# Rescheduling the GpSimd low-part subtractions (layer weights, W1, normalised activations) and the F3 slot within the FFN turn order

A Trainium2 kernel in raw Bass, reviewed for correctness before it was run.

## The reference

~~~python
import numpy as np
import jax
import jax.numpy as jnp
def _softmax(x, axis=-1):
    return jax.nn.softmax(x, axis=axis)
def _gelu(x):
    return jax.nn.gelu(x, approximate=True)
def _silu(x):
    return jax.nn.silu(x)
def _sigmoid(x):
    return jax.nn.sigmoid(x)
def _layernorm(x, axis=-1, eps=1e-05):
    m = jnp.mean(x, axis=axis, keepdims=True)
    v = jnp.var(x, axis=axis, keepdims=True)
    return (x - m) / jnp.sqrt(v + eps)
def _scatter_add(tgt, idx, src, axis=0):
    return tgt.at[idx].add(src)
def _segment_sum(src, seg, n):
    return jax.ops.segment_sum(src, seg, n)
kernel_name = 'mk_sandwich_d1_jaxref_r8_07be8e'
def setup_inputs(seed: int=0):
    np.random.seed(seed)
    _w = jnp.asarray
    def _L0_attn_setup():
        import jax, jax.numpy as jnp
        import numpy as np
        FEATURE_DIM = 16
        NUM_HEADS = 16
        HEAD_DIM = 64
        R2 = float(np.sqrt(2.0))
        RD = float(np.sqrt(FEATURE_DIM))
        RRD = float(np.sqrt(RD))
        RMS_EPS = 1e-05
        def taylor_exp(x):
            x2 = (x[..., :, None] * x[..., None, :]).reshape(*x.shape[:-1], FEATURE_DIM * FEATURE_DIM) / R2
            ones = jnp.ones_like(x[..., :1])
            return jnp.concatenate([ones, x / RRD, x2 / RD], axis=-1)
        def _reference_tuple_inner(hidden_states, Wq, Wk, Wv, Wo, g_weight):
            b, l, _ = hidden_states.shape
            q = (hidden_states @ Wq.T).reshape(b, l, NUM_HEADS, FEATURE_DIM).transpose(0, 2, 1, 3)
            k = (hidden_states @ Wk.T).reshape(b, l, NUM_HEADS, FEATURE_DIM).transpose(0, 2, 1, 3)
            v = (hidden_states @ Wv.T).reshape(b, l, NUM_HEADS, HEAD_DIM).transpose(0, 2, 1, 3)
            qf = taylor_exp(q)
            kf = taylor_exp(k)
            A_qk = jnp.einsum('bhnd,bhmd->bhnm', qf, kf)
            A_qk = jnp.tril(A_qk)
            y = jnp.einsum('bhnm,bhme->bhne', A_qk, v)
            kv_state = jnp.einsum('bhnd,bhnf->bhfd', kf, v)[:, :, None]
            rms = jax.lax.rsqrt(jnp.mean(y * y, axis=-1, keepdims=True) + RMS_EPS)
            y = y * rms * g_weight
            y = y.transpose(0, 2, 1, 3).reshape(b, l, NUM_HEADS * HEAD_DIM)
            out = y @ Wo.T
            return (out, kv_state)
        key = jax.random.key(seed)
        ks = jax.random.split(key, 5)
        b, l, d_model = (4, 256, 128)
        inp = {'hidden_states': jax.random.normal(ks[0], (b, l, d_model), dtype=jnp.float32), 'Wq': jax.random.normal(ks[1], (FEATURE_DIM * NUM_HEADS, d_model), dtype=jnp.float32) * 0.02, 'Wk': jax.random.normal(ks[2], (FEATURE_DIM * NUM_HEADS, d_model), dtype=jnp.float32) * 0.02, 'Wv': jax.random.normal(ks[3], (NUM_HEADS * HEAD_DIM, d_model), dtype=jnp.float32) * 0.02, 'Wo': jax.random.normal(ks[4], (d_model, NUM_HEADS * HEAD_DIM), dtype=jnp.float32) * 0.02, 'g_weight': jnp.ones((HEAD_DIM,), dtype=jnp.float32)}
        return inp
    _L0_attn_in = _L0_attn_setup()
    def _L0_ffn_setup():
        import jax, jax.numpy as jnp
        import numpy as np
        DIM = 128
        DEPTH = 6
        HEADS = 16
        DIM_HEAD = 64
        WINDOW = 32
        INNER = HEADS * DIM_HEAD
        DIM_INNER = int(DIM * 4 * 2 / 3)
        QK_SCALE = 8.0
        def shift_tokens(t):
            a, s = jnp.split(t, 2, -1)
            s = jnp.pad(s, ((0, 0), (1, 0), (0, 0)))[:, :-1]
            return jnp.concatenate([a, s], -1)
        def l2norm(t):
            return t / jnp.maximum(jnp.linalg.norm(t, axis=-1, keepdims=True), 1e-12)
        def rotate_half(x):
            x1, x2 = jnp.split(x, 2, -1)
            return jnp.concatenate([-x2, x1], -1)
        def rotary_tables(n):
            half = jnp.arange(0, DIM_HEAD, 2, dtype=jnp.float32)
            inv_freq = 1.0 / 10000.0 ** (half / DIM_HEAD)
            t = jnp.arange(n, dtype=jnp.float32)
            freqs = t[:, None] * inv_freq[None, :]
            freqs = jnp.concatenate([freqs, freqs], -1)
            base_scale = (half + 0.4 * DIM_HEAD) / (1.4 * DIM_HEAD)
            power = (t - n // 2) / (WINDOW // 2)
            scale = base_scale[None, :] ** power[:, None]
            scale = jnp.concatenate([scale, scale], -1)
            return (freqs, scale)
        def local_attention(q, k, v):
            b, h, n, d = q.shape
            w = WINDOW
            nw = n // w
            bq = q.reshape(b, h, nw, w, d)
            bk = k.reshape(b, h, nw, w, d)
            bv = v.reshape(b, h, nw, w, d)
            def look(t):
                p = jnp.pad(t, ((0, 0), (0, 0), (1, 0), (0, 0), (0, 0)))
                return jnp.concatenate([p[:, :, :nw], p[:, :, 1:]], axis=3)
            bk2, bv2 = (look(bk), look(bv))
            seq = jnp.arange(n).reshape(nw, w)
            seq_p = jnp.pad(seq, ((1, 0), (0, 0)), constant_values=-1)
            jt = jnp.concatenate([seq_p[:nw], seq_p[1:]], axis=1)
            it = seq[:, :, None]
            jb = jt[:, None, :]
            mask = (it < jb) | (it > jb + w) | (jb == -1)
            sim = jnp.einsum('bhwie,bhwje->bhwij', bq, bk2) * QK_SCALE
            sim = jnp.where(mask, -jnp.finfo(sim.dtype).max, sim)
            attn = jax.nn.softmax(sim, -1)
            out = jnp.einsum('bhwij,bhwje->bhwie', attn, bv2)
            return out.reshape(b, h, n, d)
        def attn_layer(x, Wqkv, qs, ksc, Wo):
            b, n, _ = x.shape
            qkv = x @ Wqkv
            q, k, v = jnp.split(qkv, 3, -1)
            sh = lambda t: t.reshape(b, n, HEADS, DIM_HEAD).transpose(0, 2, 1, 3)
            q, k, v = (sh(q), sh(k), sh(v))
            q = l2norm(q) * qs
            k = l2norm(k) * ksc
            freqs, scale = rotary_tables(n)
            cos, sin = (jnp.cos(freqs), jnp.sin(freqs))
            q = q * cos * scale + rotate_half(q) * sin * scale
            inv = 1.0 / scale
            k = k * cos * inv + rotate_half(k) * sin * inv
            out = local_attention(q, k, v)
            out = out.transpose(0, 2, 1, 3).reshape(b, n, INNER)
            return out @ Wo
        def ffn_layer(x, g, bln, W1, b1, W2, b2):
            mu = x.mean(-1, keepdims=True)
            var = ((x - mu) ** 2).mean(-1, keepdims=True)
            xn = (x - mu) / jnp.sqrt(var + 1e-05) * g + bln
            hg = xn @ W1 + b1
            a, gate = jnp.split(hg, 2, -1)
            return a * jax.nn.gelu(gate, approximate=False) @ W2 + b2
        key = jax.random.key(seed)
        ks = jax.random.split(key, 8)
        B, N = (2, 256)
        init = lambda k, shape: jax.random.normal(k, shape, jnp.float32) * 0.02
        return {'x': jax.random.normal(ks[0], (B, N, DIM), jnp.float32), 'Wqkv': init(ks[1], (DEPTH, DIM, 3 * INNER)), 'q_scale': jnp.ones((DEPTH, DIM_HEAD), jnp.float32), 'k_scale': jnp.ones((DEPTH, DIM_HEAD), jnp.float32), 'Wo': init(ks[2], (DEPTH, INNER, DIM)), 'ln_g': jnp.ones((DEPTH, DIM), jnp.float32), 'ln_b': jnp.zeros((DEPTH, DIM), jnp.float32), 'W1': init(ks[3], (DEPTH, DIM, 2 * DIM_INNER)), 'b1': jnp.zeros((DEPTH, 2 * DIM_INNER), jnp.float32), 'W2': init(ks[4], (DEPTH, DIM_INNER, DIM)), 'b2': jnp.zeros((DEPTH, DIM), jnp.float32)}
    _L0_ffn_in = _L0_ffn_setup()
    _d = {'L0_attn_hidden_states': _L0_attn_in['hidden_states'], 'L0_attn_Wq': _L0_attn_in['Wq'], 'L0_attn_Wk': _L0_attn_in['Wk'], 'L0_attn_Wv': _L0_attn_in['Wv'], 'L0_attn_Wo': _L0_attn_in['Wo'], 'L0_attn_g_weight': _L0_attn_in['g_weight'], 'L0_ffn_Wqkv': _L0_ffn_in['Wqkv'], 'L0_ffn_q_scale': _L0_ffn_in['q_scale'], 'L0_ffn_k_scale': _L0_ffn_in['k_scale'], 'L0_ffn_Wo': _L0_ffn_in['Wo'], 'L0_ffn_ln_g': _L0_ffn_in['ln_g'], 'L0_ffn_ln_b': _L0_ffn_in['ln_b'], 'L0_ffn_W1': _L0_ffn_in['W1'], 'L0_ffn_b1': _L0_ffn_in['b1'], 'L0_ffn_W2': _L0_ffn_in['W2'], 'L0_ffn_b2': _L0_ffn_in['b2']}
    _x0 = _d['L0_attn_hidden_states']
    _d['L0_attn_hidden_states'] = jax.random.normal(jax.random.fold_in(jax.random.key(seed), 1), (8, 512, 128), dtype=_x0.dtype)
    del _x0
    return _d
def reference(L0_attn_hidden_states, L0_attn_Wq, L0_attn_Wk, L0_attn_Wv, L0_attn_Wo, L0_attn_g_weight, L0_ffn_Wqkv, L0_ffn_q_scale, L0_ffn_k_scale, L0_ffn_Wo, L0_ffn_ln_g, L0_ffn_ln_b, L0_ffn_W1, L0_ffn_b1, L0_ffn_W2, L0_ffn_b2):
    def _L0_attn_ref(hidden_states, Wq, Wk, Wv, Wo, g_weight):
        import jax, jax.numpy as jnp
        import numpy as np
        FEATURE_DIM = 16
        NUM_HEADS = 16
        HEAD_DIM = 64
        R2 = float(np.sqrt(2.0))
        RD = float(np.sqrt(FEATURE_DIM))
        RRD = float(np.sqrt(RD))
        RMS_EPS = 1e-05
        def taylor_exp(x):
            x2 = (x[..., :, None] * x[..., None, :]).reshape(*x.shape[:-1], FEATURE_DIM * FEATURE_DIM) / R2
            ones = jnp.ones_like(x[..., :1])
            return jnp.concatenate([ones, x / RRD, x2 / RD], axis=-1)
        def _reference_tuple_inner(hidden_states, Wq, Wk, Wv, Wo, g_weight):
            b, l, _ = hidden_states.shape
            q = (hidden_states @ Wq.T).reshape(b, l, NUM_HEADS, FEATURE_DIM).transpose(0, 2, 1, 3)
            k = (hidden_states @ Wk.T).reshape(b, l, NUM_HEADS, FEATURE_DIM).transpose(0, 2, 1, 3)
            v = (hidden_states @ Wv.T).reshape(b, l, NUM_HEADS, HEAD_DIM).transpose(0, 2, 1, 3)
            qf = taylor_exp(q)
            kf = taylor_exp(k)
            A_qk = jnp.einsum('bhnd,bhmd->bhnm', qf, kf)
            A_qk = jnp.tril(A_qk)
            y = jnp.einsum('bhnm,bhme->bhne', A_qk, v)
            kv_state = jnp.einsum('bhnd,bhnf->bhfd', kf, v)[:, :, None]
            rms = jax.lax.rsqrt(jnp.mean(y * y, axis=-1, keepdims=True) + RMS_EPS)
            y = y * rms * g_weight
            y = y.transpose(0, 2, 1, 3).reshape(b, l, NUM_HEADS * HEAD_DIM)
            out = y @ Wo.T
            return (out, kv_state)
        return _reference_tuple_inner(hidden_states, Wq, Wk, Wv, Wo, g_weight)[0]
    def _L0_ffn_ref(x, Wqkv, q_scale, k_scale, Wo, ln_g, ln_b, W1, b1, W2, b2):
        import jax, jax.numpy as jnp
        import numpy as np
        DIM = 128
        DEPTH = 6
        HEADS = 16
        DIM_HEAD = 64
        WINDOW = 32
        INNER = HEADS * DIM_HEAD
        DIM_INNER = int(DIM * 4 * 2 / 3)
        QK_SCALE = 8.0
        def shift_tokens(t):
            a, s = jnp.split(t, 2, -1)
            s = jnp.pad(s, ((0, 0), (1, 0), (0, 0)))[:, :-1]
            return jnp.concatenate([a, s], -1)
        def l2norm(t):
            return t / jnp.maximum(jnp.linalg.norm(t, axis=-1, keepdims=True), 1e-12)
        def rotate_half(x):
            x1, x2 = jnp.split(x, 2, -1)
            return jnp.concatenate([-x2, x1], -1)
        def rotary_tables(n):
            half = jnp.arange(0, DIM_HEAD, 2, dtype=jnp.float32)
            inv_freq = 1.0 / 10000.0 ** (half / DIM_HEAD)
            t = jnp.arange(n, dtype=jnp.float32)
            freqs = t[:, None] * inv_freq[None, :]
            freqs = jnp.concatenate([freqs, freqs], -1)
            base_scale = (half + 0.4 * DIM_HEAD) / (1.4 * DIM_HEAD)
            power = (t - n // 2) / (WINDOW // 2)
            scale = base_scale[None, :] ** power[:, None]
            scale = jnp.concatenate([scale, scale], -1)
            return (freqs, scale)
        def local_attention(q, k, v):
            b, h, n, d = q.shape
            w = WINDOW
            nw = n // w
            bq = q.reshape(b, h, nw, w, d)
            bk = k.reshape(b, h, nw, w, d)
            bv = v.reshape(b, h, nw, w, d)
            def look(t):
                p = jnp.pad(t, ((0, 0), (0, 0), (1, 0), (0, 0), (0, 0)))
                return jnp.concatenate([p[:, :, :nw], p[:, :, 1:]], axis=3)
            bk2, bv2 = (look(bk), look(bv))
            seq = jnp.arange(n).reshape(nw, w)
            seq_p = jnp.pad(seq, ((1, 0), (0, 0)), constant_values=-1)
            jt = jnp.concatenate([seq_p[:nw], seq_p[1:]], axis=1)
            it = seq[:, :, None]
            jb = jt[:, None, :]
            mask = (it < jb) | (it > jb + w) | (jb == -1)
            sim = jnp.einsum('bhwie,bhwje->bhwij', bq, bk2) * QK_SCALE
            sim = jnp.where(mask, -jnp.finfo(sim.dtype).max, sim)
            attn = jax.nn.softmax(sim, -1)
            out = jnp.einsum('bhwij,bhwje->bhwie', attn, bv2)
            return out.reshape(b, h, n, d)
        def attn_layer(x, Wqkv, qs, ksc, Wo):
            b, n, _ = x.shape
            qkv = x @ Wqkv
            q, k, v = jnp.split(qkv, 3, -1)
            sh = lambda t: t.reshape(b, n, HEADS, DIM_HEAD).transpose(0, 2, 1, 3)
            q, k, v = (sh(q), sh(k), sh(v))
            q = l2norm(q) * qs
            k = l2norm(k) * ksc
            freqs, scale = rotary_tables(n)
            cos, sin = (jnp.cos(freqs), jnp.sin(freqs))
            q = q * cos * scale + rotate_half(q) * sin * scale
            inv = 1.0 / scale
            k = k * cos * inv + rotate_half(k) * sin * inv
            out = local_attention(q, k, v)
            out = out.transpose(0, 2, 1, 3).reshape(b, n, INNER)
            return out @ Wo
        def ffn_layer(x, g, bln, W1, b1, W2, b2):
            mu = x.mean(-1, keepdims=True)
            var = ((x - mu) ** 2).mean(-1, keepdims=True)
            xn = (x - mu) / jnp.sqrt(var + 1e-05) * g + bln
            hg = xn @ W1 + b1
            a, gate = jnp.split(hg, 2, -1)
            return a * jax.nn.gelu(gate, approximate=False) @ W2 + b2
        for i in range(DEPTH):
            x = attn_layer(shift_tokens(x), Wqkv[i], q_scale[i], k_scale[i], Wo[i]) + x
            x = ffn_layer(shift_tokens(x), ln_g[i], ln_b[i], W1[i], b1[i], W2[i], b2[i]) + x
        return x
    x = L0_attn_hidden_states
    x = x + _layernorm(_L0_attn_ref(_layernorm(x, axis=-1), L0_attn_Wq, L0_attn_Wk, L0_attn_Wv, L0_attn_Wo, L0_attn_g_weight), axis=-1)
    x = x + _layernorm(_L0_ffn_ref(_layernorm(x, axis=-1), L0_ffn_Wqkv, L0_ffn_q_scale, L0_ffn_k_scale, L0_ffn_Wo, L0_ffn_ln_g, L0_ffn_ln_b, L0_ffn_W1, L0_ffn_b1, L0_ffn_W2, L0_ffn_b2), axis=-1)
    return x
_drawn_inputs = setup_inputs
def setup_inputs(seed=0):
    import zlib
    import numpy as np
    out = dict(_drawn_inputs(seed))
    spreads = {'L0_attn_g_weight': (1.0, 0.2),
     'L0_ffn_q_scale': (1.0, 0.6),
     'L0_ffn_k_scale': (1.0, 0.6),
     'L0_ffn_ln_g': (1.0, 0.6),
     'L0_ffn_ln_b': (0.0, 0.8),
     'L0_ffn_b1': (0.0, 0.8),
     'L0_ffn_b2': (0.0, 0.338)}
    factors = {'L0_ffn_W1': 4.556, 'L0_ffn_W2': 4.467}
    for name, (base, spread) in spreads.items():
        noise = np.random.default_rng([zlib.crc32(name.encode()), seed]).standard_normal(out[name].shape)
        drawn = base * np.exp(spread * noise) if base else spread * noise
        out[name] = jnp.asarray(drawn.astype(out[name].dtype))
    for name, factor in factors.items():
        out[name] = (out[name] * factor).astype(out[name].dtype)
    return out
~~~

## The kernel before

This version passed the check below.

Parts that the change does not touch are left out, as marked.

~~~python
from contextlib import ExitStack
import numpy as np
import concourse.bass as bass
from concourse import mybir
F32 = mybir.dt.float32
F32R = mybir.dt.float32r
BF16 = mybir.dt.bfloat16
ACT = mybir.ActivationFunctionType
ALU = mybir.AluOpType
AX_X = mybir.AxisListType.X
NB, L, D = 8, 512, 128
DEPTH = 6
F1 = 341
FP = [(0, 128), (128, 128), (256, 85)]
EPS = 1e-5
NEG = -1.0e30
NS = 8 * NB * DEPTH
PARTS = [(0,), (1,), (2, 3)]
TWIN = np.arange(64) // 2 + 32 * (np.arange(64) % 2)
CONST = {}
CONST_COLS = 0
for _n, _w in (("ident", 128), ("cm", 128), ("om", 1), ("tri", 128), ("hsel", 64), ("hilo", 3), ("tsel", 256),
# ... lines 23 to 26 left out
KEPT = CONST["bsel"][0]
STAGED = {n: CONST[n][0] - KEPT for n in ("bsel", "mask")}
def constants():
# ... lines 30 to 53 left out
    part("mask")[:] = np.tile(m, (1, 8))
# ... lines 55 to 71 left out
class Order:
# ... lines 73 to 75 left out
    def put(self, stage, *key, banks=()):
        n = self.count.get(stage, 0) + 1
        self.count[stage] = self.rank[stage, key] = n
        self.line.append((stage, key))
        for i, (at, by, of, last) in enumerate(banks):
            if at is None:
                at = self.ring.pop(0)
                self.ring.append(at)
            self.hold(at, stage, key, i)
            self.busy[at] = (by, of * (n - 1) + last)
        return n
    def hold(self, at, stage, key, i):
        self.bank[stage, key, i] = at
        self.free[stage, key, i] = self.busy.get(at)
    def keep(self, at, by, value):
        self.busy[at] = (by, value)
# ... lines 92 to 106 left out
def norm_stages(o, kind, b):
# ... lines 108 to 113 left out
    rel = {"in": "in_dve", "mid": "mid_dve", "x": "xa_dve", "end": "end_dve"}[kind]
    per = 2 if kind == "x" else 1
    o.put("N4", kind, b, banks=[(None, rel, 1, 1)])
    o.keep(o.bank["N4", (kind, b), 0], rel, per * (b + 1))
def order():
    o = Order()
    o.ring = [6, 7]
    def norm(kind, b):
        rel, per = {"in": ("in_dve", 1), "mid": ("mid_dve", 1), "x": ("xa_dve", 2)}[kind]
        return [lambda: o.put("N1", kind, b, banks=[(None, "n1_act", 2, 2)]),
                lambda: (o.put("N2", kind, b, banks=[(None, "n2_dve", 1, 1)]), o.put("N3", kind, b)),
                lambda: (o.put("N4", kind, b, banks=[(None, rel, 1, 1)]), o.keep(o.bank["N4", (kind, b), 0], rel, per * (b + 1)))]
    def batch(b):
        at = {}
        def do(t, f, *a, **kw):
            at.setdefault(24 * b + t, []).append(lambda: f(*a, **kw))
        do(-36, o.put, "AL", b, banks=[(None, "al_act", 1, 1)])
        for t, f in zip((-34, -32, -30), norm("in", b)):
# ... lines 132 to 141 left out
        do(25, o.put, "AR", b, 1)
        do(25, o.put, "AI1", b)
        do(26, o.put, "AI2", b)
        do(28, o.put, "AI3", b)
        for hp in range(8):
            do(29 + hp // 2, o.put, "AM", b, hp, banks=[(None, "am_dve", 1, 1)])
            do(31 + hp // 2, o.put, "AO", b, hp)
        mid, x = norm("mid", b), norm("x", b)
        do(36, mid[0])
        do(38, mid[1])
        do(40, mid[2])
        do(40, o.put, "AZ", b)
        do(43, x[0])
        do(45, x[1])
        do(47, x[2])
        do(47, o.put, "AW", b)
        return at
    plans = [batch(b) for b in range(NB)]
    for t in range(-36, 24 * NB + 24):
        if 0 <= t + 1 < 24 * NB:
            o.put("AS", t + 1)
        for plan in plans:
            for f in plan.get(t, ()):
                f()
        if 0 <= t < 24 * NB:
            o.put("AY", t)
            if t % 3 == 2:
                o.put("AE", t // 24, t % 24 // 3)
    o.ring, o.busy = [5, 6, 7], {}
    def group(st, i, by, value):
        at = o.ring.pop(0)
        o.ring.append(at)
        o.hold(at, st, (i,), 0)
        o.busy[at] = (by, value)
        o.put(st, i)
    def fill(u, k):
        if not 0 <= u < NB * DEPTH:
            return
        if k == 3:
            group("WO", u, "wo_dve", 2 * u + 2)
        elif k == 4:
            group("F1", u, "f1_act", 2 * u + 2)
        elif k == 5:
            group("F2", u, "f2_dve", 4 * u + 1)
            o.put("F2n", u)
        elif k == 6:
            group("F3", u, "f3_dve", u + 1)
        elif k == 8:
            group("F5", u, "f5_dve", 2 * u + 2)
    def feed(u, i):
        group("F4g", 3 * u + i, "f4_act", 3 * u + i + 1)
        group("F4a", 3 * u + i, "f4_dve", 3 * u + i + 1)
    turn = {}
    def do(n, f, *a):
        turn.setdefault(n, []).append(lambda: f(*a))
    for l in range(DEPTH):
        first = 64 * l
        at = [first - 13 + c for c in range(8)] + [first - 5, first - 4, first - 1, first]
        if l == 0:
            at = [-8, -8, -8, -7, -7, -6, -6, -5, -5, -4, -4, -3]
        for c in range(3):
            do(at[0] - 2 if l else -9, o.put, "LW", 12 * l + c)
        for c in range(12):
            do(at[c], o.put, "WC", 12 * l + c)
            if c < 9:
                do(at[c], o.put, "LW", 12 * l + c + 3)
        do(first + 1, o.put, "L1", l)
        do(first + 3, group, "WB", l, "wb_dve", l + 1)
        do(first + 9, o.put, "W1", l)
        do(first + 4 if l else -9, o.put, "LO", l)
        do(first + 9 if l else -9, o.put, "L2", l)
    for u in range(NB * DEPTH):
        do(8 * u - 9, o.put, "XS", u)
    vp = {7: (1, 0), 0: (0, 1), 1: (0, 2), 2: (0, 3), 3: (0, 4), 4: (0, 5), 5: (0, 6), 6: (0, 7)}
    for n in range(-9, NS + 9):
        u, k, m, p = n // 8, n % 8, n // 2, (n - 3) // 2
        even = n % 2 == 0
        scores, values = 0 <= m < NS // 2, 0 <= p < NS // 2
        ss = 0 <= n + 7 < NS
        for f in turn.get(n, ()):
            f()
        late = k == 7 and 0 <= u - 1 < NB * DEPTH
        if even and scores:
            o.put("S1", m)
        if late:
            o.put("TB", u - 1, 0)
            feed(u - 1, 0)
        if even and values:
            o.put("PV", p, 2)
        if ss:
            o.put("SS", 2 * n + 14)
            o.put("SS", 2 * n + 15)
        if not even and values:
            o.put("PV", p, 0)
        if n % 4 == 0 and 0 <= n + 4 < NS:
            o.put("NM1", (n + 4) // 4)
        if n % 4 == 1 and 0 <= n + 3 < NS:
            group("RQ", (n + 3) // 4, "rq_act", (n + 3) // 4 + 1)
        if 0 <= n + 3 < NS:
            o.put("RB", n + 3)
        if 0 <= n + 2 < NS:
            o.put("PR", n + 2)
        if even and scores:
            o.put("S3", m, 0)
        if not even and scores:
            o.put("NP", m)
        if late:
            feed(u - 1, 1)
        v, j = vp[k]
        if 0 <= u + v < NB * DEPTH:
            group("VP", 8 * (u + v) + j, "vp_act", 8 * (u + v) + j + 1)
        if 0 <= n + 8 < NS:
            group("PJ", 2 * n + 16, "pj_dve", 2 * n + 17)
        if values:
            o.put("PV", p, 3 if even else 1)
            if even:
                o.put("PVn", p)
        if even and scores:
            o.put("S3", m, 1)
        if n % 4 == 0 and 0 <= n + 4 < NS:
            o.put("NM2", (n + 4) // 4)
        if late:
            feed(u - 1, 2)
            o.put("TB", u - 1, 1)
        if 0 <= n + 8 < NS:
            group("PJ", 2 * n + 17, "pj_dve", 2 * n + 18)
        if scores:
            o.put("SU" if even else "TT", m)
        if ss:
            o.put("AD", 2 * n + 14)
            o.put("AD", 2 * n + 15)
        fill(u - 1, k)
        if k == 0:
            fill(u - 2, 8)
    def final(b):
        o.put("E1", b)
        yield
        yield from norm_stages(o, "end", b)
        o.put("E2", b)
        yield
        o.put("E3", b, banks=[(None, "e3_act", 1, 1)])
        yield
    for b in range(0, NB, 2):
        turns(final(b), final(b + 1))
    return o
def build(nc, xin, cst, awq, awk, awv, awo, wqkv, wo, w1, w2, vec, out):
    o = order()
    no = o.no
    with ExitStack() as ctx:
        def sb(name, shape, dt=F32, c=ctx):
            return c.enter_context(nc.sbuf_tensor(name, shape, dt))
        x1d = nc.dram_tensor("x1_scratch", (128, NB, L), F32, kind="Internal").ap()
        rootd = nc.dram_tensor("root_scratch", (2, 16, L), F32, kind="Internal").ap()
        PS = ctx.enter_context(nc.psum_tensor("PS", [128, 8, 512], F32))
        bank = [PS[:, i, :] for i in range(8)]
        X = sb("X", [128, NB, L + 1])
        C = sb("C", [128, KEPT])
        VEC = sb("VEC", [128, DEPTH, 16])
        identb = sb("identb", [128, 128], BF16)
        maskb = sb("maskb", [128, 512], BF16)
        N = [sb(f"N{i}", [128, 4, 4]) for i in range(3)]
        with ExitStack() as ca:
            WH = sb("WH", [128, 3072], F32R, ca)
            WL = sb("WL", [128, 3072], F32R, ca)
            WOA = sb("WOA", [128, 8, 128], F32, ca)
            V = sb("VA", [128, 4, 1024], F32, ca)
            AO = [sb(f"AO{i}", [128, 8, L], F32, ca) for i in range(2)]
            bselr = sb("bselr", [128, 1024], F32R, ca)
            cumt = [sb(f"cumt{i}", [128, 32], F32, ca) for i in range(2)]
            CS = [sb(f"CS{i}", [128, 4], F32, ca) for i in range(2)]
            XR = [sb(f"XR{i}", [128, L], F32, ca) for i in range(4)]
            T = [sb(f"T{i}", [128, L], F32, ca) for i in range(14)]
            SQ = [sb(f"sq{i}", [128, L], F32, ca) for i in range(5)]
            R = [sb(f"R{i}", [128, L], F32R, ca) for i in range(2)]
            XP = [(sb(f"XH{i}", [128, L], F32R, ca), sb(f"XL{i}", [128, L], F32R, ca)) for i in range(2)]
            P = [sb(f"PA{i}", [128, 2, L], F32, ca) for i in range(3)]
            QA = sb("QA", [128, 6, L], F32R, ca)
            KA = sb("KA", [128, 6, L], F32R, ca)
        LH = sb("LH", [128, 3072], F32R)
        LL = sb("LL", [128, 3072], F32R)
        WS = sb("WS", [128, 3, 256])
        W1s = WS[:, :, :].rearrange("p a c -> p (a c)")[:, 0:2 * F1]
        LO = sb("LO", [128, 8, 128])
# ... lines 325 to 327 left out
        LX = [(sb(f"LXH{i}", [128, L], F32R), sb(f"LXL{i}", [128, L], F32R)) for i in range(2)]
        BI = [sb(f"BI{i}", [128, 8]) for i in range(2)]
        Q = sb("Q", [128, 8, L])
        K = sb("K", [128, 8, L])
        VV = sb("VV", [128, 4, 1024])
        AOT = sb("AOT", [128, 8, L])
        TPB = sb("TPB", [128, 5, 2, L])
        TR = [sb(f"TR{i}", [128, 2, L]) for i in range(2)]
        TP = [TPB[:, i, :, :] for i in range(4)]
        SX = [sb(f"SX{i}", [128, L]) for i in range(3)]
        SC = sb("SC", [128, 16, 2, 32])
        PP = [sb(f"PP{i}", [128, 2, 16, 32]) for i in range(2)]
        PX = sb("PX", [128, 16, 32])
        MX = sb("MX", [128, 16])
        BQ = [sb(f"BQ{i}", [128, 16]) for i in range(2)]
        RQ = [sb(f"RQ{i}", [128, 2, 16]) for i in range(2)]
        SM = sb("SM", [128, 16])
        RC = [sb(f"RC{i}", [128, 16]) for i in range(2)]
        NV = sb("NV", [128, 3, 128])
        RB = [sb(f"RB{i}", [128, L]) for i in range(2)]
        XCH = sb("XCH", [128, L], F32R)
        XCL = sb("XCL", [128, L], F32R)
        H = [sb(f"H{i}", [128, L]) for i in range(3)]
        VAR = sb("VAR", [128, 4, 4])
# ... lines 352 to 358 left out
        class Sems(dict):
            def __missing__(self, n):
                self[n] = ctx.enter_context(nc.semaphore(n))
                return self[n]
        sem = Sems()
        class Waits:
            def __init__(self, e):
                self.e, self.seen = e, {}
            def wait_ge(self, name, value):
                if self.seen.get(name, 0) < value:
                    self.seen[name] = value
                    self.e.wait_ge(sem[name], value)
# ... lines 371 to 374 left out
        def nxc(kind, b):
            return TP[2 + b % 2][:, 0, :] if kind == "end" else T[{"in": 3, "mid": 4, "x": 5}[kind]][:, :]
        def nsq(kind, b):
            return SX[b % 2] if kind == "end" else SQ[0]
        def free(on, stage, key, i=0):
            f = o.free[stage, key, i]
            if f:
                on.wait_ge(f[0], f[1])
        def lb(u):
            return u // NB, u % NB
        def rq(m):
            return RQ[m // 2 % 2][:, m % 2, :]
        def xready(u):
            l, b = lb(u)
            return ("f5_dve", 2 * (u - NB) + 2) if l else ("xa_dve", 16)
        def sync_program(e):
            on = Waits(e)
# ... lines 392 to 399 left out
            for st, key in o.line:
# ... lines 401 to 410 left out
                elif st == "E1":
                    b, = key
                    on.wait_ge(f"x1_out{b}", 16)
                    if b > 1:
                        on.wait_ge("e3_pe", b - 1)
                    else:
                        on.wait_ge("ad_pool", o.count["AD"])
                    e.dma_start(TP[b % 2][:, 1, :], x1d[:, b, :]).then_inc(sem[f"x1_in{b % 2}"], 16)
                elif st == "E3":
                    b, = key
                    on.wait_ge("e3_act", b + 1)
                    e.dma_start(out[b].rearrange("(a p) d -> p a d", p=128),
                                TP[b % 2][:, 0, :].rearrange("p (a d) -> p a d", a=4)).then_inc(sem[f"y_out{b}"], 16)
                elif st == "PJ" and key[0] % 2:
                    n = key[0] // 2
                    if n > 1:
# ... lines 427 to 448 left out
                elif st == "TT":
# ... lines 450 to 455 left out
                    e.dma_start(z[96:128, 1, :, :].rearrange("p (x c) a -> p x c a", c=4)[:, :, 0:3, :],
                                a[0:32, :, :].rearrange("p (x c) a -> p x c a", c=4)[:, :, 1:4, :]).then_inc(sem[f"px_in{m % 2}"], 16)
            for b in range(NB):
                on.wait_ge(f"y_out{b}", 16)
                on.wait_ge(f"x1_out{b}", 16)
        def tensor_program(e):
# ... lines 462 to 472 left out
            for st, key in o.line:
# ... lines 474 to 481 left out
                elif st == "N1":
                    kind, b = key
                    src = TP[b % 2][:, 0, :] if kind == "end" else (T[6] if kind == "mid" else XR[b % 4])
                    if kind == "in":
                        on.wait_ge("al_act", b + 1)
                    elif kind == "mid":
                        on.wait_ge("ao_act", b + 1)
                    elif kind == "x":
                        on.wait_ge("az_pool", b + 1)
                    else:
                        on.wait_ge("e1_act", 2 * no("E1", b))
                    free(on, st, key)
# ... lines 494 to 506 left out
                elif st == "AQ":
# ... lines 508 to 514 left out
                    c = slice(1024 * n + 128 * hp, 1024 * n + 128 * hp + 128)
                    mm3(bk(st, key)[:, :], WH[:, c], WL[:, c], xh[:, :], xl[:, :]).then_inc(sem["aq_pe"], 1)
                elif st == "AV":
                    b, i, n = key
# ... lines 519 to 525 left out
                    k = slice(128 * i, 128 * i + 128)
                    mm3(bk(st, key)[:, :], xh[:, k], xl[:, k], WH[:, c], WL[:, c]).then_inc(sem["av_pe"], 1)
                elif st == "AC":
                    b, = key
# ... lines 530 to 535 left out
                    for hp in range(8):
                        c = slice(2048 + 128 * hp, 2176 + 128 * hp)
                        mm(g[:, 4 * hp:4 * hp + 4], WH[:, c].bitcast(F32), CS[b % 2][:, :], hp == 0, False, skip_group_check=True)
                        p = mm(g[:, 4 * hp:4 * hp + 4], WL[:, c].bitcast(F32), CS[b % 2][:, :], False, hp == 7, skip_group_check=True)
                    p.then_inc(sem["ac_pe"], 1)
                elif st == "AS":
# ... lines 542 to 568 left out
                elif st == "AR":
                    b, k = key
                    on.wait_ge("ae_act", 8 * b + 4 * k + 4)
                    if k == 0 and b:
                        on.wait_ge("ao_act", b)
                    for c in range(4):
# ... lines 575 to 606 left out
                elif st == "PJ":
                    i, = key
                    u, hp, w = i // 16, i // 2 % 8, i % 2
                    xh, xl = LX[u % 2]
                    on.wait_ge("wc_pool", 12 * (u // NB) + hp + 1)
                    on.wait_ge("xs_pool", u + 1)
                    free(on, st, key)
                    c = slice(1024 * w + 128 * hp, 1024 * w + 128 * hp + 128)
                    mm3(bk(st, key)[:, :], LH[:, c], LL[:, c], xh[:, :], xl[:, :]).then_inc(sem["pj_pe"], 1)
                elif st == "SS":
                    i, = key
                    if i % 8 == 0 and i:
                        on.wait_ge("nm_dve", 4 * (i // 8) - 3)
                    on.wait_ge("pj_act", i + 1)
# ... lines 621 to 625 left out
                elif st == "VP":
                    j, = key
                    u, hf, c = j // 8, j // 4 % 2, j % 4
                    xh, xl = LX[u % 2]
                    on.wait_ge("wc_pool", 12 * (u // NB) + 10 + 2 * hf)
                    on.wait_ge("xs_pool", u + 1)
                    free(on, st, key)
                    t, w = slice(128 * c, 128 * c + 128), slice(2048 + 512 * hf, 2560 + 512 * hf)
                    mm3(bk(st, key)[:, :], xh[:, t], xl[:, t], LH[:, w], LL[:, w]).then_inc(sem["vp_pe"], 1)
                elif st == "S1":
# ... lines 636 to 641 left out
                    for hp in range(2 * m % 8, 2 * m % 8 + 2):
                        for c in range(4):
                            for r in range(4):
                                j = 4 * c + r
                                first = 0 if j else 32
                                at = 256 * (hp % 2) + 64 * c
                                for s in range(2):
                                    p = mm(bank[s][32 * r:32 * r + 32, at + first:at + 64],
                                           Q[64 * s:64 * s + 64, hp, 32 * j:32 * j + 32],
                                           K[64 * s:64 * s + 64, hp, 32 * j - 32 + first:32 * j + 32], False,
                                           hp % 2 == 1 and j > 11, skip_group_check=True)
                    p.then_inc(sem["s1_pe"], 1)
                elif st == "RQ":
# ... lines 655 to 658 left out
                elif st == "PV":
                    p, rho = key
                    u, half = p // 4, p % 4 // 2
                    if rho == 0:
# ... lines 663 to 665 left out
                        if p:
                            on.wait_ge("pv_act", p)
                    else:
                        on.wait_ge("pv_pe", 4 * p + rho)
                    for c in range(4):
                        for x in range(2):
                            for s in range(2):
# ... lines 673 to 676 left out
                                y = mm(bank[2 + x][64 * s:64 * s + 64, 32 * j:32 * j + 32 * w],
                                       VV[32 * r:32 * r + 32, c, 64 * h:64 * h + 64],
                                       PP[p % 2][32 * r:32 * r + 32, 0:w, 8 * s + 4 * x + c, :],
                                       rho == 0 and c == 0, rho == 3 and c == 3, skip_group_check=True)
                    y.then_inc(sem["pv_pe"], 1)
                elif st == "WO":
# ... lines 683 to 696 left out
                elif st == "F2":
# ... lines 698 to 702 left out
                    p.then_inc(sem["f2_pe"], 1)
                elif st == "F3":
                    u, = key
                    on.wait_ge("f2_dve", 4 * u + 4)
# ... lines 707 to 725 left out
        def vector_program(e):
# ... lines 727 to 754 left out
            for n in range(6):
                src = AOf[:, 512 * n:512 * n + 512]
                c = slice(512 * n, 512 * n + 512)
                on.wait_ge("aw_act", n + 1)
                e.tensor_tensor(WL[:, c], src, WH[:, c].bitcast(F32), ALU.subtract).then_inc(sem["aw_dve"], 1)
            tb = CONST["tab"][0]
            for st, key in o.line:
# ... lines 762 to 806 left out
                elif st == "AE":
# ... lines 808 to 810 left out
                    if b > 1:
                        on.wait_ge("ao_pe", b - 1)
                    else:
                        on.wait_ge("aw_dve", 6)
                    on.wait_ge("ay_pe", 24 * b + 3 * hp + 3)
# ... lines 816 to 927 left out
                elif st == "F2n":
# ... lines 929 to 935 left out
                    e.scalar_tensor_tensor(y, t, 1.5, x, ALU.add, ALU.mult).then_inc(sem["f2_dve"], 1)
                elif st == "F3":
                    u, = key
                    on.wait_ge("f1_act", 2 * u + 2)
                    on.wait_ge("f3_pe", u + 1)
                    e.tensor_tensor(H[2][:, :], H[1][:, :], bk(st, key)[:, :], ALU.mult).then_inc(sem["f3_dve"], 1)
                elif st == "F4a":
                    u, i = key[0] // 3, key[0] % 3
                    l, n = u // NB, FP[i][1]
                    on.wait_ge("f4_act", key[0] + 1)
                    on.wait_ge("f4_pe", 2 * key[0] + 2)
# ... lines 947 to 956 left out
        def scalar_program(e):
# ... lines 958 to 965 left out
            for n in range(6):
                if n < 4:
                    on.wait_ge("rep_pool", 3 * (n // 2) + 3)
                    src = AOf[:, 512 * n:512 * n + 512]
                else:
                    on.wait_ge("awv_in", 16)
                    src = AOf[:, 512 * n:512 * n + 512]
                e.copy(WH[:, 512 * n:512 * n + 512], src).then_inc(sem["aw_act"], 1)
            for st, key in o.line:
                if st == "LW":
                    i, = key
                    l, c = i // 12, i % 12
                    if i == 0:
                        on.wait_ge("xa_dve", 16)
                        for b in range(NB):
                            on.wait_ge(f"x1_out{b}", 16)
                    elif c < 3:
                        on.wait_ge("w1_pool", l)
                    else:
                        on.wait_ge("wc_pool", i - 2)
                    if c < 8:
                        src = wqkv[l][:, 0:2048].rearrange("p (w c) -> p w c", w=2)[:, :, 128 * c:128 * c + 128]
                        dst = WS[:, i % 3, :].rearrange("p (w c) -> p w c", w=2)
                    else:
                        src, dst = wqkv[l][:, 256 * c:256 * c + 256], WS[:, i % 3, :]
                    e.dma_start(dst, src).then_inc(sem[f"ws_in{i % 3}"], 16)
# ... lines 992 to 995 left out
                elif st == "LO":
                    l, = key
                    if l:
                        on.wait_ge("wo_pe", 8 * l)
                    else:
                        on.wait_ge("xa_dve", 16)
                    e.dma_start(LO[:, :, :], wo[l].rearrange("(c p) d -> p c d", p=128)).then_inc(sem["wo_in"], 16)
                elif st == "L2":
                    l, = key
                    if l:
                        on.wait_ge("f5_pe", 8 * l)
                    else:
                        on.wait_ge("xa_dve", 16)
                    for i, (at, n) in enumerate(FP):
                        e.dma_start(W2[0:n, i, :], w2[l, at:at + n, :]).then_inc(sem["w2_in"], 16)
                elif st == "WC":
                    i, = key
                    l, c = i // 12, i % 12
                    if l:
                        if c < 8:
                            on.wait_ge("pj_pe", 128 * l - 14 + 2 * c)
                        else:
                            on.wait_ge("vp_pe", 64 * l - 4 * (c < 10))
                    on.wait_ge(f"ws_in{i % 3}", 16 * (i // 3) + 16)
                    if c < 8:
                        dst = LH[:, 0:2048].rearrange("p (w c) -> p w c", w=2)[:, :, 128 * c:128 * c + 128]
                        src = WS[:, i % 3, :].rearrange("p (w c) -> p w c", w=2)
                    else:
                        dst, src = LH[:, 256 * c:256 * c + 256], WS[:, i % 3, :]
                    e.copy(dst, src).then_inc(sem["wc_act"], 1)
                elif st == "W1":
                    l, = key
                    if l:
# ... lines 1029 to 1031 left out
                elif st == "XS":
# ... lines 1033 to 1036 left out
                    on.wait_ge(*xready(u))
                    e.copy(LX[u % 2][0][:, :], X[:, u % NB, 0:L]).then_inc(sem["xs_act"], 1)
                elif st == "F3":
                    u, = key
                    if u:
                        on.wait_ge("f4_pe", 6 * u)
                    on.wait_ge("f3_dve", u + 1)
                    e.copy(XCH[:, :], H[2][:, :]).then_inc(sem["xc_act"], 1)
                elif st == "AL":
# ... lines 1046 to 1051 left out
                elif st == "N1":
                    kind, b = key
                    r = no(st, *key)
                    if kind == "end" and b < 2:
                        on.wait_ge("ss_pe", o.count["SS"])
                    elif r > 1:
                        on.wait_ge("n2_pe", r - 1 if kind != "end" else no("N2", "end", b - 2))
                    on.wait_ge("n1_pe", r)
                    e.activation(nsq(kind, b)[:, :], bk(st, key)[:, :], ACT.Square).then_inc(sem["n1_act"], 1)
                    if kind == "in" and b:
                        on.wait_ge("ax_pool", b)
                        on.wait_ge("cs_dve", 3 * b)
                    elif kind == "mid" and b:
                        on.wait_ge("mid_dve", b)
                    elif kind == "x" and b:
                        on.wait_ge("xa_dve", 2 * b)
                    elif kind == "end" and b > 1:
                        on.wait_ge("e2_pool", b - 1)
                    e.copy(nxc(kind, b), bk(st, key)[:, :]).then_inc(sem["n1_act"], 1)
# ... lines 1071 to 1089 left out
                elif st == "AV":
                    b, i, n = key
                    if b:
                        on.wait_ge("ay_pe", 24 * (b - 1) + 12 + 12 * n)
                    else:
                        on.wait_ge("aw_dve", 6)
                        on.wait_ge("cc_dve", 3)
# ... lines 1097 to 1119 left out
                elif st == "AI3":
                    b, = key
                    on.wait_ge("ai2_dve", 3 * b + 3)
                    e.copy(T[13][:, :].bitcast(F32R), T[12][:, :]).then_inc(sem["ai3_act"], 1)
                elif st == "AO" and key[1] == 7:
                    b, hp = key
                    if b:
# ... lines 1127 to 1129 left out
                elif st == "E1":
                    b, = key
                    u = TP[b % 2][:, 0, :]
                    if b > 1:
                        on.wait_ge(f"y_out{b - 2}", 16)
                    else:
                        on.wait_ge("ad_pool", o.count["AD"])
                    on.wait_ge("f5_dve", 2 * (NB * (DEPTH - 1) + b) + 2)
                    e.copy(u[0:64, :], X[0:64, b, 0:L]).then_inc(sem["e1_act"], 1)
                    e.copy(u[64:128, :], X[64:128, b, 1:1 + L]).then_inc(sem["e1_act"], 1)
# ... lines 1140 to 1143 left out
                elif st == "TB":
                    table("natural_log_exp_and_others" if key[1] else "gelu_and_others")
                elif st == "PJ":
                    i, = key
# ... lines 1148 to 1197 left out
                    u, = key
                    on.wait_ge("f2_dve", 4 * u + 1)
                    ln_exp(VAR[:, 2, :], VAR[:, 0, :], VAR[:, 1, :], -0.5, "f2_act", u + 1)
                elif st == "F4g":
                    u, i = key[0] // 3, key[0] % 3
                    l, n = u // NB, FP[i][1]
                    if u:
                        on.wait_ge("f5_pe", u)
                    on.wait_ge("xc_pool", u + 1)
                    on.wait_ge("wb_dve", l + 1)
                    on.wait_ge("f4_pe", 2 * key[0] + 1)
                    e.activation(H[i][0:n, :], bk(st, key)[0:n, :], ACT.Gelu, bias=BI[l % 2][0:n, 3 + i:4 + i]).then_inc(sem["f4_act"], 1)
        def gpsimd_program(e):
            on = Waits(e)
            for z in CS:
                e.memset(z[:, 0:1], 0.0).then_inc(sem["zero_pool"], 1)
            e.memset(X[:, :, 0:1], 0.0)
            e.memset(AOf[:, 0:2048], 0.0).then_inc(sem["zero_pool"], 2)
            on.wait_ge("zero_pool", 4)
            for n, name in ((0, "awq_in"), (1, "awk_in")):
                dst = AOf[:, 1024 * n:1024 + 1024 * n].rearrange("p (h c) -> p h c", c=64)
                src = Vf[:, 3072 + 256 * n:3328 + 256 * n].rearrange("p (h c) -> p h c", c=16)
                on.wait_ge(name, 16)
                for i in range(3):
                    e.tensor_copy(dst[:, :, 16 * i:16 * i + 16], src).then_inc(sem["rep_pool"], 1)
            for st, key in o.line:
                if st == "AX":
                    b, = key
                    xh, xl = XP[b % 2]
                    on.wait_ge("ax_act", b + 1)
                    e.tensor_tensor(xl[:, :], T[3][:, :], xh[:, :].bitcast(F32), ALU.subtract).then_inc(sem["ax_pool"], 1)
                elif st == "AZ":
                    b, = key
                    on.wait_ge("mid_dve", b + 1)
                    e.tensor_tensor(XR[b % 4][:, :], XR[b % 4][:, :], T[6][:, :], ALU.add).then_inc(sem["az_pool"], 1)
                elif st == "E2":
                    b, = key
                    r = TP[b % 2][:, 1, :]
                    on.wait_ge(f"x1_in{b % 2}", 16 * (b // 2) + 16)
                    on.wait_ge("end_dve", b + 1)
                    e.tensor_tensor(r, r, TP[2 + b % 2][:, 0, :], ALU.add).then_inc(sem["e2_pool"], 1)
                elif st == "WB":
                    l, = key
                    on.wait_ge("wb_pe", l + 1)
                    e.tensor_scalar(W1s, W1s, VEC[:, l, 0:1], None, ALU.mult).then_inc(sem["wb_pool"], 1)
                elif st == "W1":
                    l, = key
                    if l == 0:
                        for z in (W1H, W1L):
                            e.memset(z[:, :, F1:384].bitcast(F32), 0.0)
                    on.wait_ge("w1_act", l + 1)
                    e.tensor_tensor(W1L[:, :, 0:F1], W1s.rearrange("p (w c) -> p w c", w=2), W1H[:, :, 0:F1].bitcast(F32),
                                    ALU.subtract).then_inc(sem["w1_pool"], 1)
                elif st == "WC":
                    i, = key
                    c = i % 12
                    if c < 8:
                        hi, lo = (z[:, 0:2048].rearrange("p (w c) -> p w c", w=2)[:, :, 128 * c:128 * c + 128] for z in (LH, LL))
                        src = WS[:, i % 3, :].rearrange("p (w c) -> p w c", w=2)
                    else:
                        hi, lo, src = LH[:, 256 * c:256 * c + 256], LL[:, 256 * c:256 * c + 256], WS[:, i % 3, :]
                    on.wait_ge("wc_act", i + 1)
                    e.tensor_tensor(lo, src, hi.bitcast(F32), ALU.subtract).then_inc(sem["wc_pool"], 1)
                elif st == "PR":
                    n, = key
                    dst = K[:, n % 8, :]
                    on.wait_ge("ad_pool", 2 * n + 2)
                    on.wait_ge(f"rb_in{n % 2}", 32 * (n // 2) + 32)
                    e.tensor_tensor(dst, dst, RB[n % 2][:, :], ALU.mult).then_inc(sem["pr_pool"], 1)
                elif st == "XS":
                    u, = key
                    b = u % NB
                    xh, xl = LX[u % 2]
                    on.wait_ge("xs_act", u + 1)
                    e.tensor_tensor(xl[:, :], X[:, b, 0:L], xh[:, :].bitcast(F32), ALU.subtract).then_inc(sem["xs_pool"], 1)
                elif st == "F3":
                    u, = key
                    on.wait_ge("xc_act", u + 1)
                    e.tensor_tensor(XCL[:, :], H[2][:, :], XCH[:, :].bitcast(F32), ALU.subtract).then_inc(sem["xc_pool"], 1)
                elif st == "AD":
                    i, = key
                    n, w = i // 2, i % 2
                    if n > 7:
                        on.wait_ge("s1_pe", n // 2 - 3)
                    on.wait_ge("pj_dve", i + 1)
                    on.wait_ge(f"t3_in{n % 2}", 32 * (n // 2) + 32)
                    e.tensor_tensor((Q, K)[w][:, n % 8, :], TPB[:, n % 3, w, :], TR[n % 2][:, w, :], ALU.add).then_inc(sem["ad_pool"], 1)
                elif st == "NP":
                    m, = key
                    on.wait_ge("su_dve", 2 * m + 2)
                    sc = SC[:, :, :, :].rearrange("p g x k -> p g (x k)")
                    e.tensor_tensor(sc, sc, RC[m % 2][:, :].rearrange("p (g o) -> p g o", o=1).broadcast_to([128, 16, 64]),
                                    ALU.mult).then_inc(sem["np_pool"], 1)
        block = ctx.enter_context(nc.Block())
        @block.sync
        def _(e):
            sync_program(e)
        @block.tensor
        def _(e):
            tensor_program(e)
        @block.vector
        def _(e):
            vector_program(e)
        @block.scalar
        def _(e):
            scalar_program(e)
        @block.gpsimd
        def _(e):
            gpsimd_program(e)
def kernel(**inputs):
    import numpy as _np
    import concourse.bacc as _bacc
    from concourse import mybir as _mybir
    from concourse.bass_utils import run_bass_kernel_spmd as _run
    g = {k: _np.asarray(v) for k, v in inputs.items()}
    vec = _np.zeros((128, DEPTH, 16), _np.float32)
    for l in range(DEPTH):
        vec[:, l, 0] = g["L0_ffn_ln_g"][l]
        vec[:, l, 1] = g["L0_ffn_ln_b"][l]
        for i, (o, n) in enumerate(FP):
            vec[0:n, l, 2 + i] = g["L0_ffn_b1"][l, o:o + n]
# ... lines 1319 to 1336 left out
    for name, a in data:
        a = _np.ascontiguousarray(a)
        arrays["in_" + name] = a
        args.append(nc.dram_tensor("in_" + name, a.shape, _mybir.dt.from_np(a.dtype), kind="ExternalInput").ap())
    o = nc.dram_tensor("out_0", (NB, L, D), F32, kind="ExternalOutput").ap()
# ... lines 1342 to 1345 left out
~~~

## The change

The high/low float32r split of the layer weights, of W1 and of the normalised activations is each time a ScalarE copy followed by a GpSimd subtraction, and GpSimd used to sit at that subtraction until the copy was done. The change gives the subtractions their own stages, `WL`, `W1l` and `F3l`, placed at the end of the turn after `AD`, so that GpSimd does its rotary, key-scaling and softmax work first. `F3` itself moves forward in its turn, between `VP` and the first half of the projections, so that its result is ready before `F3l`. Layer 0 keeps `WL` directly after `WC`, because its prologue packs several chunks into one turn.

~~~diff
--- before.py
+++ after.py
@@ -183,18 +183,19 @@
             group("F1", u, "f1_act", 2 * u + 2)
         elif k == 5:
             group("F2", u, "f2_dve", 4 * u + 1)
             o.put("F2n", u)
-        elif k == 6:
-            group("F3", u, "f3_dve", u + 1)
         elif k == 8:
             group("F5", u, "f5_dve", 2 * u + 2)
     def feed(u, i):
         group("F4g", 3 * u + i, "f4_act", 3 * u + i + 1)
         group("F4a", 3 * u + i, "f4_dve", 3 * u + i + 1)
     turn = {}
     def do(n, f, *a):
         turn.setdefault(n, []).append(lambda: f(*a))
+    last = {}
+    def tail(n, f, *a):
+        last.setdefault(n, []).append(lambda: f(*a))
     for l in range(DEPTH):
         first = 64 * l
         at = [first - 13 + c for c in range(8)] + [first - 5, first - 4, first - 1, first]
         if l == 0:
@@ -202,13 +203,18 @@
         for c in range(3):
             do(at[0] - 2 if l else -9, o.put, "LW", 12 * l + c)
         for c in range(12):
             do(at[c], o.put, "WC", 12 * l + c)
+            if l:
+                tail(at[c], o.put, "WL", 12 * l + c)
+            else:
+                do(at[c], o.put, "WL", c)
             if c < 9:
                 do(at[c], o.put, "LW", 12 * l + c + 3)
         do(first + 1, o.put, "L1", l)
         do(first + 3, group, "WB", l, "wb_dve", l + 1)
         do(first + 9, o.put, "W1", l)
+        tail(first + 9, o.put, "W1l", l)
         do(first + 4 if l else -9, o.put, "LO", l)
         do(first + 9 if l else -9, o.put, "L2", l)
     for u in range(NB * DEPTH):
         do(8 * u - 9, o.put, "XS", u)
@@ -249,8 +255,10 @@
             feed(u - 1, 1)
         v, j = vp[k]
         if 0 <= u + v < NB * DEPTH:
             group("VP", 8 * (u + v) + j, "vp_act", 8 * (u + v) + j + 1)
+        if k == 6 and 0 <= u - 1 < NB * DEPTH:
+            group("F3", u - 1, "f3_dve", u)
         if 0 <= n + 8 < NS:
             group("PJ", 2 * n + 16, "pj_dve", 2 * n + 17)
         if values:
             o.put("PV", p, 3 if even else 1)
@@ -269,8 +277,12 @@
             o.put("SU" if even else "TT", m)
         if ss:
             o.put("AD", 2 * n + 14)
             o.put("AD", 2 * n + 15)
+        for f in last.get(n, ()):
+            f()
+        if k == 6 and 0 <= u - 1 < NB * DEPTH:
+            o.put("F3l", u - 1)
         fill(u - 1, k)
         if k == 0:
             fill(u - 2, 8)
     def final(b):
@@ -1239,17 +1251,17 @@
                 elif st == "WB":
                     l, = key
                     on.wait_ge("wb_pe", l + 1)
                     e.tensor_scalar(W1s, W1s, VEC[:, l, 0:1], None, ALU.mult).then_inc(sem["wb_pool"], 1)
-                elif st == "W1":
+                elif st == "W1l":
                     l, = key
                     if l == 0:
                         for z in (W1H, W1L):
                             e.memset(z[:, :, F1:384].bitcast(F32), 0.0)
                     on.wait_ge("w1_act", l + 1)
                     e.tensor_tensor(W1L[:, :, 0:F1], W1s.rearrange("p (w c) -> p w c", w=2), W1H[:, :, 0:F1].bitcast(F32),
                                     ALU.subtract).then_inc(sem["w1_pool"], 1)
-                elif st == "WC":
+                elif st == "WL":
                     i, = key
                     c = i % 12
                     if c < 8:
                         hi, lo = (z[:, 0:2048].rearrange("p (w c) -> p w c", w=2)[:, :, 128 * c:128 * c + 128] for z in (LH, LL))
@@ -1269,9 +1281,9 @@
                     b = u % NB
                     xh, xl = LX[u % 2]
                     on.wait_ge("xs_act", u + 1)
                     e.tensor_tensor(xl[:, :], X[:, b, 0:L], xh[:, :].bitcast(F32), ALU.subtract).then_inc(sem["xs_pool"], 1)
-                elif st == "F3":
+                elif st == "F3l":
                     u, = key
                     on.wait_ge("xc_act", u + 1)
                     e.tensor_tensor(XCL[:, :], H[2][:, :], XCH[:, :].bitcast(F32), ALU.subtract).then_inc(sem["xc_pool"], 1)
                 elif st == "AD":
~~~

## The check

The check is the build for the chip, then a run in the instruction-level simulator with its race detector on. The run must end, and the outputs must be finite and agree with the reference within bounds. The ways it can end:

A. it passes
B. a data race: two accesses to the same memory (SBUF, PSUM or DRAM) that nothing orders, a PSUM bank conflict among them
C. a semaphore race: a wait that different increments can meet, or an increment or clear that is not ordered with a wait and can change what the wait sees
D. deadlock or hang: instructions wait on each other for ever, whether the build finds the cycle, the simulator stops, or the run times out
E. NaN or inf turns up in an output or on the way
F. wrong values: finite, but they differ from the reference by more than the check allows
G. a read of memory that was never written or still holds another tile's data, or an access out of bounds
H. the build refuses the kernel: no space, an operand or instruction that the hardware rules do not allow, or a check of the builder such as low-precision accumulation
I. the chip stops the program with an error

## The review, before the run

Every engine walks the single list `o.line` in order and blocks at its waits. A schedule is therefore safe if each wait names work that stands earlier in the list. A wait on later work is safe only if the engine doing that work can reach it without the waiter. The change moves only GpSimd work later and `F3` earlier, so the question is who waits on `wc_pool`, `w1_pool`, `xc_pool` and `f3_*`.

**F3 and F3l.** `F3` for unit u-1 is in the k==6 turn. Its inputs `f2_dve` 4u+4 and `f1_act` come from k==5 and earlier. The release value is still the unit index plus one, and `group` recomputes the ring of banks 5, 6 and 7, so `free` follows the new order. The `XCL` write waits on `xc_act`, which lies behind the ScalarE wait `f4_pe` 6u. The shown `xc_pool` waiter, `F4g`, comes at k==7, after `F3l`. `H[2]` is next overwritten by `F4g`, behind that wait. Safe.

**W1l.** It runs at the end of turn 64l+9. The first `F4g` of the layer is at 64l+15. The next layer's `LW` with c<3 waits `w1_pool` at turn 64(l+1)-15. The padding memset for l==0 moves with it. Safe.

**WL against PJ and VP.** Chunk c<8 is subtracted at turn 64l-13+c and first used by `PJ` at 64l-8+c. Chunk 9 is ready at 64l-4 and `VP` needs it at 64l-1. Chunk 11 is ready at 64l and is needed at 64l+3. `LL` is not overwritten early, since `wc_act` lies behind the `pj_pe` and `vp_pe` waits in `WC`. Safe.

**WL against LW.** This deserves the least trust. ScalarE's `LW` for chunk c>=3 does `on.wait_ge("wc_pool", i - 2)`, which asks for `WL` of chunk i-3. The generator puts `LW` 12l+c+3 in the same turn as `WC` 12l+c, at the turn's start. For l>0, `WL` 12l+c is now at the turn's end, so the wait points forward in the list. It survives only if GpSimd can reach the end of that turn with no ScalarE work that follows `LW`.

- `PR` n+2 needs `RB` n+2, put one turn before.
- `NP` needs `SU` from the turn before.
- `AD` 2n+14 and 2n+15 need `PJ` and its DMA from the turn before, and an older `S1`.
- `XS` is the exception: GpSimd waits `xs_act` u+1, which ScalarE produces in its own `XS` branch.

`XS` u is at turn 8u-9. For u=8l that is 64l-9, which equals `at[4]` = first-13+4. The XS loop runs after the layer loop, so its entry is appended after `LW`. With l=1, turn 55 reads `WC` 16, `LW` 19, `XS` 8, and so on, with `WL` 16 last.

- ScalarE copies chunk 16, then at `LW` 19 waits for `wc_pool` >= 17. Only 16 increments exist, from `WL` 0 to 15. The seventeenth is `WL` 16.
- GpSimd reaches `XS` 8 first and waits for `xs_act` >= 9. The ninth increment is ScalarE's copy in `XS` 8, which stands after `LW` 19.

ScalarE waits for GpSimd and GpSimd waits for ScalarE. The `seen` cache cannot skip either wait, since both values are new. Before the change GpSimd did its chunk-16 subtraction at `WC` 16, ahead of `XS` 8, so the cycle did not exist.

The other turns holding an `LW` (c = 0 to 3 and 5 to 8) contain no `XS`. They only stall ScalarE until `AD` is done. Turn 64l-1 has an `XS` with `WC` chunk 10, but no `LW`. Layer 0 keeps `WL` before `LW`, so the first layer starts normally and the stop comes in turn 55, while layer 1's weights are being prepared.

**Other modes.** Shapes, dtypes, operands and arithmetic are unchanged. No wait was removed, and the checks above found no unordered access before the stop.

A 1%, B 2%, C 1%, D 94%, E 0.5%, F 0.5%, G 0.5%, H 0.3%, I 0.2%.

Forecast: D

## The result

The version deadlocked.

~~~text
DeadlockException: Deadlock detected!
simulate(): machine quiescent with 43 timeline(s) still parked — deadlock:
  core 0 I-12891: parked on DeviceAcquire { device: Engine { engine: PE, component: WAIT_STAGE }, role: OTHER, parts: DeviceParts { mask: 65535, mode: 0 } }
  core 0 I-12891: parked on SemWait { wait: SyncWait { sync_type: semaphore, id: 207, ant_name: Some("f4_act"), wait_mode: sem_ge_imm, wait_value: Some(16), wait_reg: None }, receive_overhead_ns: 29 }
  core 0 I-12892: parked on DeviceAcquire { device: Engine { engine: PE, component: WAIT_STAGE }, role: OTHER, parts: DeviceParts { mask: 65535, mode: 0 } }
  core 0 I-12893: parked on DeviceAcquire { device: Engine { engine: PE, component: WAIT_STAGE }, role: OTHER, parts: DeviceParts { mask: 65535, mode: 0 } }
  core 0 I-12895: parked on DeviceAcquire { device: Engine { engine: PE, component: WAIT_STAGE }, role: OTHER, parts: DeviceParts { mask: 65535, mode: 0 } }
  core 0 I-12896: parked on DeviceAcquire { device: Engine { engine: PE, component: WAIT_STAGE }, role: OTHER, parts: DeviceParts { mask: 65535, mode: 0 } }
  core 0 I-12897: parked on DeviceAcquire { device: Engine { engine: PE, component: WAIT_STAGE }, role: OTHER, parts: DeviceParts { mask: 65535, mode: 0 } }
  core 0 I-12899: parked on DeviceAcquire { device: Engine { engine: PE, component: WAIT_STAGE }, role: OTHER, parts: DeviceParts { mask: 65535, mode: 0 } }
  core 0 I-12900: parked on DeviceAcquire { device: Engine { engine: PE, component: WAIT_STAGE }, role: OTHER, parts: DeviceParts { mask: 65535, mode: 0 } }
  core 0 I-12907: parked on DeviceAcquire { device: Engine { engine: PE, component: ISSUE_QUEUE }, role: OTHER, parts: DeviceParts { mask: 65535, mode: 0 } }
  core 0 I-12907: parked on DeviceAcquire { device: Engine { engine: PE, component: SEQ }, role: OTHER, parts: DeviceParts { mask: 65535, mode: 0 } }
  core 0 I-47930: parked on SemWait { wait: SyncWait { sync_type: semaphore, id: 207, ant_name: Some("f4_act"), wait_mode: sem_ge_imm, wait_value: Some(16), wait_reg: None }, recei
~~~

## The repair

A later version passed the same check. Against the failing version:

~~~diff
--- before.py
+++ after.py
@@ -203,21 +203,21 @@
         for c in range(3):
             do(at[0] - 2 if l else -9, o.put, "LW", 12 * l + c)
         for c in range(12):
             do(at[c], o.put, "WC", 12 * l + c)
             if l:
                 tail(at[c], o.put, "WL", 12 * l + c)
             else:
                 do(at[c], o.put, "WL", c)
             if c < 9:
-                do(at[c], o.put, "LW", 12 * l + c + 3)
-        do(first + 1, o.put, "L1", l)
-        do(first + 3, group, "WB", l, "wb_dve", l + 1)
+                do(at[c] + 2 * (l > 0), o.put, "LW", 12 * l + c + 3)
+        do(first + 2, o.put, "L1", l)
+        do(first + 4, group, "WB", l, "wb_dve", l + 1)
         do(first + 9, o.put, "W1", l)
         tail(first + 9, o.put, "W1l", l)
         do(first + 4 if l else -9, o.put, "LO", l)
         do(first + 9 if l else -9, o.put, "L2", l)
     for u in range(NB * DEPTH):
         do(8 * u - 9, o.put, "XS", u)
     vp = {7: (1, 0), 0: (0, 1), 1: (0, 2), 2: (0, 3), 3: (0, 4), 4: (0, 5), 5: (0, 6), 6: (0, 7)}
     for n in range(-9, NS + 9):
         u, k, m, p = n // 8, n % 8, n // 2, (n - 3) // 2
~~~

## Why

`o.line` is one list, and each engine walks it in order and blocks at its waits. The change moved GpSimd's weight subtraction from `WC` to a new stage `WL`. For l>0, `tail(at[c], o.put, "WL", 12 * l + c)` places that stage at the end of the turn. The reload `do(at[c], o.put, "LW", 12 * l + c + 3)` stayed at the start of the same turn. ScalarE's `LW` branch does `on.wait_ge("wc_pool", i - 2)`. For chunk i this asks for the `WL` of chunk i-3, which is now later in the same turn.

A forward wait does not deadlock while GpSimd can reach and finish that `WL` without ScalarE work that stands after `LW`. In one turn of each layer after layer 0 it cannot. For l=1, `first` is 64 and `at[4]` is 55. The unit loop puts `XS` u at `8 * u - 9`, so u=8 also falls in turn 55. That loop runs after the layer loop, so turn 55 reads `WC` 16, `LW` 19, `XS` 8, then `F4g` 15 and later `WL` 16.

- ScalarE, at `LW` 19, waits for `wc_pool` >= 17. `WL` 0 to 15 give 16. The seventeenth comes from `WL` 16, later in the list on GpSimd.
- GpSimd, at `XS` 8 and ahead of `WL` 16, waits for `xs_act` >= 9. That increment is ScalarE's copy in `XS` 8, which stands after `LW` 19.

Each engine waits for an increment that lies behind the other's wait.

The message shows the victims. In turn 55, `late` holds with u=6, so `feed(u - 1, 0)` puts `F4g` 3·5+0 = 15. Its ScalarE activation gives the sixteenth `f4_act`, and it stands after `LW` 19. TensorE is parked on `f4_act` >= 16. With ring 5, 6, 7, the groups of turn 55 start `F4g` 15, `F4a` 15, `F4g` 16, `F4a` 16. The fourth returns to the first one's bank, whose release is exactly `f4_act` 16. Vector's `F4a` 15 also waits for `f4_act` 16, and I-47930 may be that wait. The printed text does not name its engine.

In the repair, `do(at[c] + 2 * (l > 0), o.put, "LW", 12 * l + c + 3)` removes the cycle. `LW` c+3 now comes two turns after `WC` c, so `WL` c is already behind it in the list. Turn 55 now holds `LW` 17, which waits for 15, given by `WL` 14 in turn 53. `LW` 19 moves to turn 57. Each reload still precedes its own `WC`: chunk 3 is loaded at first-11 for first-10, chunk 8 at first-6 for first-5, and chunk 11 at first-3 for first. This is a cure, because the forward wait is gone and no wait was dropped.

Moving `L1` and `WB` one turn later is not needed for this cycle. The last `WL` of a layer is at turn `first` at the latest, already before `first + 1`. The body of `L1` is left out, so the reason for the shift is not settled. No run tested the `LW` move alone.

The shown list is cut off before any wait on `wc_pool` or `xs_act`, so those two waits come from the code. The bound `f4_act` 16 says only that ScalarE stopped after `F4g` 14 (turn 47) and before completing `F4g` 15. Turn 55 is the place in that span where the shown lines close a cycle.

## On a chip

The chip would hang too: both waits are ordinary semaphore waits in fixed per-engine streams, so the execute would end in a timeout (not run). This rests on the code and on the Trainium skill's page "Debugging Trainium Hangs", which lists an unsatisfiable set of semaphore waits as a cause of kernel hangs.

## The review in hindsight

The review found the fault and forecast the right letter. The deciding step was to ask, for the new forward wait of `LW` on `WL`, what GpSimd must pass before it gets there, and to go through `PR`, `NP`, `AD` and `XS` one by one. Of these, only `XS` needs ScalarE work from the same turn.

The numbers hold up: turn 55, `wc_pool` >= 17 against 16 increments, `xs_act` >= 9. The insertion order of `turn` (layer loop before unit loop) put `XS` 8 after `LW` 19, and the review read that from the code. The tool's `f4_act` 16 belongs to `F4g` 15 in that same turn, which agrees.

The review did not say how the stop would appear on other engines. A reader of the tool text needs that step, because the printed part shows TensorE victims and neither partner of the cycle.

## What to carry to other kernels

When work on one engine is moved later in a shared program order, list every wait on its semaphore and check whether the producer still stands before the waiter. Where a wait now points forward, walk the producer's engine up to that point and look for any wait that depends, directly or through a third engine, on work that the waiter does afterwards. Include the turns where schedules of different periods coincide, since here only one turn per layer held both `LW` and `XS`. In a deadlock report, map the printed semaphore value back to its stage and turn, because the engine shown may be only a victim.
